# Per-token-tile completion semaphores for the expert scatter and gather DMAs, and a reordering of the router's exponential and the interleaved score-maxima steps on ScalarE and VectorE

A Trainium2 kernel in raw Bass, reviewed for correctness before it was run.

## The reference

~~~python
import numpy as np
import jax
import jax.numpy as jnp
def _softmax(x, axis=-1):
    return jax.nn.softmax(x, axis=axis)
def _gelu(x):
    return jax.nn.gelu(x, approximate=True)
def _silu(x):
    return jax.nn.silu(x)
def _sigmoid(x):
    return jax.nn.sigmoid(x)
def _layernorm(x, axis=-1, eps=1e-05):
    m = jnp.mean(x, axis=axis, keepdims=True)
    v = jnp.var(x, axis=axis, keepdims=True)
    return (x - m) / jnp.sqrt(v + eps)
def _scatter_add(tgt, idx, src, axis=0):
    return tgt.at[idx].add(src)
def _segment_sum(src, seg, n):
    return jax.ops.segment_sum(src, seg, n)
kernel_name = 'mk_prb_d2_jaxref_r8_426ccc'
def setup_inputs(seed: int=0):
    np.random.seed(seed)
    _w = jnp.asarray
    def _L0_attn_setup():
        import jax, jax.numpy as jnp
        import numpy as np
        D_MODEL = 128
        NUM_HEADS = 16
        HEAD_DIM = D_MODEL // NUM_HEADS
        key = jax.random.key(seed)
        k1, k2, k3, k4 = jax.random.split(key, 4)
        x = jax.random.normal(k1, (4, 256, D_MODEL), dtype=jnp.float32)
        w_qkv = jax.random.normal(k2, (D_MODEL, 3 * D_MODEL), dtype=jnp.float32) * (1.0 / np.sqrt(D_MODEL))
        w_out = jax.random.normal(k3, (D_MODEL, D_MODEL), dtype=jnp.float32) * (1.0 / np.sqrt(D_MODEL))
        b_out = jax.random.normal(k4, (D_MODEL,), dtype=jnp.float32) * 0.01
        return {'x': x, 'w_qkv': w_qkv, 'w_out': w_out, 'b_out': b_out}
    _L0_attn_in = _L0_attn_setup()
    def _L0_ffn_setup():
        import jax, jax.numpy as jnp
        import numpy as np
        BLOCK = 16
        _GRID = jnp.array([0.0, 0.5, 1.0, 1.5, 2.0, 3.0, 4.0, 6.0], dtype=jnp.float32)
        _MID = jnp.array([0.25, 0.75, 1.25, 1.75, 2.5, 3.5, 5.0], dtype=jnp.float32)
        def fp4_quant_dequant(x):
            shape = x.shape
            xb = x.reshape(shape[:-1] + (shape[-1] // BLOCK, BLOCK))
            scale = jnp.max(jnp.abs(xb), axis=-1, keepdims=True) / 6.0
            scale = jnp.maximum(scale, jnp.float32(1e-12))
            xn = xb / scale
            idx = jnp.searchsorted(_MID, jnp.abs(xn))
            q = _GRID[idx] * jnp.sign(xn) * scale
            return q.reshape(shape)
        def fp4_linear(x, w):
            xq = fp4_quant_dequant(x)
            wq = fp4_quant_dequant(w)
            return jnp.einsum('bsk,nk->bsn', xq, wq)
        key = jax.random.key(seed)
        k1, k2, k3, k4 = jax.random.split(key, 4)
        H, I = (128, 352)
        x = jax.random.normal(k1, (4, 512, H), dtype=jnp.float32)
        w_gate = jax.random.normal(k2, (I, H), dtype=jnp.float32) * 0.02
        w_up = jax.random.normal(k3, (I, H), dtype=jnp.float32) * 0.02
        w_down = jax.random.normal(k4, (H, I), dtype=jnp.float32) * 0.02
        return {'x': x, 'w_gate': w_gate, 'w_up': w_up, 'w_down': w_down}
    _L0_ffn_in = _L0_ffn_setup()
    def _L1_attn_setup():
        import jax, jax.numpy as jnp
        import numpy as np
        import math
        D_MODEL = 128
        NUM_HEADS = 16
        D_K = D_MODEL // NUM_HEADS
        B, S = (2, 256)
        def _linear_weight(key, out_f, in_f):
            return jax.random.normal(key, (out_f, in_f), jnp.float32) * math.sqrt(2.0 / in_f)
        key = jax.random.key(seed)
        ks = jax.random.split(key, 5)
        x = jax.random.normal(ks[0], (B, S, D_MODEL), jnp.float32)
        return {'x': x, 'Wq': _linear_weight(ks[1], D_MODEL, D_MODEL), 'bq': jnp.zeros((D_MODEL,), jnp.float32), 'Wk': _linear_weight(ks[2], D_MODEL, D_MODEL), 'bk': jnp.zeros((D_MODEL,), jnp.float32), 'Wv': _linear_weight(ks[3], D_MODEL, D_MODEL), 'bv': jnp.zeros((D_MODEL,), jnp.float32), 'Wo': _linear_weight(ks[4], D_MODEL, D_MODEL), 'bo': jnp.zeros((D_MODEL,), jnp.float32)}
    _L1_attn_in = _L1_attn_setup()
    def _L1_ffn_setup():
        import jax, jax.numpy as jnp
        import numpy as np
        B, T, C = (2, 64, 128)
        I = 512
        E = 8
        K = 2
        key = jax.random.key(seed)
        ks = jax.random.split(key, 8)
        s = 0.02
        return {'x': jax.random.normal(ks[0], (B, T, C), jnp.float32), 'Wr1': jax.random.normal(ks[1], (C, C // 4), jnp.float32) * s, 'br1': jnp.zeros((C // 4,), jnp.float32), 'Wr2': jax.random.normal(ks[2], (C // 4, E), jnp.float32) * s, 'br2': jnp.zeros((E,), jnp.float32), 'Ws1': jax.random.normal(ks[3], (C, I), jnp.float32) * s, 'bs1': jnp.zeros((I,), jnp.float32), 'Ws2': jax.random.normal(ks[4], (I, C), jnp.float32) * s, 'bs2': jnp.zeros((C,), jnp.float32), 'We1': jax.random.normal(ks[5], (E, C, I), jnp.float32) * s, 'be1': jnp.zeros((E, I), jnp.float32), 'We2': jax.random.normal(ks[6], (E, I, C), jnp.float32) * s, 'be2': jnp.zeros((E, C), jnp.float32)}
    _L1_ffn_in = _L1_ffn_setup()
    _d = {'L0_attn_x': _L0_attn_in['x'], 'L0_attn_w_qkv': _L0_attn_in['w_qkv'], 'L0_attn_w_out': _L0_attn_in['w_out'], 'L0_attn_b_out': _L0_attn_in['b_out'], 'L0_ffn_w_gate': _L0_ffn_in['w_gate'], 'L0_ffn_w_up': _L0_ffn_in['w_up'], 'L0_ffn_w_down': _L0_ffn_in['w_down'], 'L1_attn_Wq': _L1_attn_in['Wq'], 'L1_attn_bq': _L1_attn_in['bq'], 'L1_attn_Wk': _L1_attn_in['Wk'], 'L1_attn_bk': _L1_attn_in['bk'], 'L1_attn_Wv': _L1_attn_in['Wv'], 'L1_attn_bv': _L1_attn_in['bv'], 'L1_attn_Wo': _L1_attn_in['Wo'], 'L1_attn_bo': _L1_attn_in['bo'], 'L1_ffn_Wr1': _L1_ffn_in['Wr1'], 'L1_ffn_br1': _L1_ffn_in['br1'], 'L1_ffn_Wr2': _L1_ffn_in['Wr2'], 'L1_ffn_br2': _L1_ffn_in['br2'], 'L1_ffn_Ws1': _L1_ffn_in['Ws1'], 'L1_ffn_bs1': _L1_ffn_in['bs1'], 'L1_ffn_Ws2': _L1_ffn_in['Ws2'], 'L1_ffn_bs2': _L1_ffn_in['bs2'], 'L1_ffn_We1': _L1_ffn_in['We1'], 'L1_ffn_be1': _L1_ffn_in['be1'], 'L1_ffn_We2': _L1_ffn_in['We2'], 'L1_ffn_be2': _L1_ffn_in['be2']}
    _x0 = _d['L0_attn_x']
    _d['L0_attn_x'] = jax.random.normal(jax.random.fold_in(jax.random.key(seed), 1), (8, 512, 128), dtype=_x0.dtype)
    del _x0
    return _d
def reference(L0_attn_x, L0_attn_w_qkv, L0_attn_w_out, L0_attn_b_out, L0_ffn_w_gate, L0_ffn_w_up, L0_ffn_w_down, L1_attn_Wq, L1_attn_bq, L1_attn_Wk, L1_attn_bk, L1_attn_Wv, L1_attn_bv, L1_attn_Wo, L1_attn_bo, L1_ffn_Wr1, L1_ffn_br1, L1_ffn_Wr2, L1_ffn_br2, L1_ffn_Ws1, L1_ffn_bs1, L1_ffn_Ws2, L1_ffn_bs2, L1_ffn_We1, L1_ffn_be1, L1_ffn_We2, L1_ffn_be2):
    def _L0_attn_ref(x, w_qkv, w_out, b_out):
        import jax, jax.numpy as jnp
        import numpy as np
        D_MODEL = 128
        NUM_HEADS = 16
        HEAD_DIM = D_MODEL // NUM_HEADS
        B, T, C = x.shape
        qkv = (x @ w_qkv).reshape(B, T, 3, NUM_HEADS, HEAD_DIM)
        q, k, v = (qkv[:, :, 0], qkv[:, :, 1], qkv[:, :, 2])
        scores = jnp.einsum('bthd,bshd->bhts', q, k) / np.sqrt(HEAD_DIM).astype(np.float32)
        weights = jax.nn.softmax(scores, axis=-1)
        attn = jnp.einsum('bhts,bshd->bthd', weights, v).reshape(B, T, C)
        return attn @ w_out + b_out
    def _L0_ffn_ref(x, w_gate, w_up, w_down):
        import jax, jax.numpy as jnp
        import numpy as np
        BLOCK = 16
        _GRID = jnp.array([0.0, 0.5, 1.0, 1.5, 2.0, 3.0, 4.0, 6.0], dtype=jnp.float32)
        _MID = jnp.array([0.25, 0.75, 1.25, 1.75, 2.5, 3.5, 5.0], dtype=jnp.float32)
        def fp4_quant_dequant(x):
            shape = x.shape
            xb = x.reshape(shape[:-1] + (shape[-1] // BLOCK, BLOCK))
            scale = jnp.max(jnp.abs(xb), axis=-1, keepdims=True) / 6.0
            scale = jnp.maximum(scale, jnp.float32(1e-12))
            xn = xb / scale
            idx = jnp.searchsorted(_MID, jnp.abs(xn))
            q = _GRID[idx] * jnp.sign(xn) * scale
            return q.reshape(shape)
        def fp4_linear(x, w):
            xq = fp4_quant_dequant(x)
            wq = fp4_quant_dequant(w)
            return jnp.einsum('bsk,nk->bsn', xq, wq)
        gate = fp4_linear(x, w_gate)
        y = fp4_linear(x, w_up)
        h = jax.nn.silu(gate) * y
        return fp4_linear(h, w_down)
    def _L1_attn_ref(x, Wq, bq, Wk, bk, Wv, bv, Wo, bo):
        import jax, jax.numpy as jnp
        import numpy as np
        import math
        D_MODEL = 128
        NUM_HEADS = 16
        D_K = D_MODEL // NUM_HEADS
        B, S = (2, 256)
        def _linear_weight(key, out_f, in_f):
            return jax.random.normal(key, (out_f, in_f), jnp.float32) * math.sqrt(2.0 / in_f)
        b, s, _ = x.shape
        q = jnp.einsum('bsd,ed->bse', x, Wq) + bq
        k = jnp.einsum('bsd,ed->bse', x, Wk) + bk
        v = jnp.einsum('bsd,ed->bse', x, Wv) + bv
        q = q.reshape(b, s, NUM_HEADS, D_K).transpose(0, 2, 1, 3)
        k = k.reshape(b, s, NUM_HEADS, D_K).transpose(0, 2, 1, 3)
        v = v.reshape(b, s, NUM_HEADS, D_K).transpose(0, 2, 1, 3)
        scores = jnp.einsum('bhqd,bhkd->bhqk', q, k) / math.sqrt(D_K)
        attn = jax.nn.softmax(scores, axis=-1)
        out = jnp.einsum('bhqk,bhkd->bhqd', attn, v)
        out = out.transpose(0, 2, 1, 3).reshape(b, s, D_MODEL)
        return jnp.einsum('bsd,ed->bse', out, Wo) + bo
    def _L1_ffn_ref(x, Wr1, br1, Wr2, br2, Ws1, bs1, Ws2, bs2, We1, be1, We2, be2):
        import jax, jax.numpy as jnp
        import numpy as np
        B, T, C = (2, 64, 128)
        I = 512
        E = 8
        K = 2
        Bb, Tt, Cc = x.shape
        xf = x.reshape(-1, Cc)
        logits = jax.nn.relu(xf @ Wr1 + br1) @ Wr2 + br2
        gates = jax.nn.softmax(logits, axis=-1)
        tg, ti = jax.lax.top_k(gates, K)
        tg = jax.nn.softmax(tg / K, axis=-1)
        out = jax.nn.silu(xf @ Ws1 + bs1) @ Ws2 + bs2
        for e in range(E):
            h = jax.nn.silu(xf @ We1[e] + be1[e]) @ We2[e] + be2[e]
            w = jnp.sum(tg * (ti == e), axis=-1)
            out = out + w[:, None] * h
        return out.reshape(Bb, Tt, Cc)
    x = L0_attn_x
    xn = _layernorm(x, axis=-1)
    x = x + _L0_attn_ref(xn, L0_attn_w_qkv, L0_attn_w_out, L0_attn_b_out) + _L0_ffn_ref(xn, L0_ffn_w_gate, L0_ffn_w_up, L0_ffn_w_down)
    xn = _layernorm(x, axis=-1)
    x = x + _L1_attn_ref(xn, L1_attn_Wq, L1_attn_bq, L1_attn_Wk, L1_attn_bk, L1_attn_Wv, L1_attn_bv, L1_attn_Wo, L1_attn_bo) + _L1_ffn_ref(xn, L1_ffn_Wr1, L1_ffn_br1, L1_ffn_Wr2, L1_ffn_br2, L1_ffn_Ws1, L1_ffn_bs1, L1_ffn_Ws2, L1_ffn_bs2, L1_ffn_We1, L1_ffn_be1, L1_ffn_We2, L1_ffn_be2)
    return x
_drawn_inputs = setup_inputs
def setup_inputs(seed=0):
    import zlib
    import numpy as np
    out = dict(_drawn_inputs(seed))
    spreads = {'L1_attn_bq': (0.0, 0.1),
     'L1_attn_bk': (0.0, 2.0),
     'L1_attn_bv': (0.0, 0.1),
     'L1_attn_bo': (0.0, 0.1),
     'L1_ffn_br1': (0.0, 0.364),
     'L1_ffn_br2': (0.0, 0.1),
     'L1_ffn_bs1': (0.0, 0.468),
     'L1_ffn_bs2': (0.0, 0.1),
     'L1_ffn_be1': (0.0, 0.603),
     'L1_ffn_be2': (0.0, 0.1)}
    factors = {'L0_ffn_w_gate': 4.069,
     'L0_ffn_w_up': 3.968,
     'L0_ffn_w_down': 4.007,
     'L0_attn_b_out': 3.401}
    for name, (base, spread) in spreads.items():
        noise = np.random.default_rng([zlib.crc32(name.encode()), seed]).standard_normal(out[name].shape)
        drawn = base * np.exp(spread * noise) if base else spread * noise
        out[name] = jnp.asarray(drawn.astype(out[name].dtype))
    for name, factor in factors.items():
        out[name] = (out[name] * factor).astype(out[name].dtype)
    return out
~~~

## The kernel before

This version passed the check below.

Parts that the change does not touch are left out, as marked.

~~~python
import concourse.bass as bass
from concourse import mybir
from concourse.alu_op_type import AluOpType as ALU
from contextlib import ExitStack
FP32 = mybir.dt.float32
BF16 = mybir.dt.bfloat16
I32 = mybir.dt.int32
U32 = mybir.dt.uint32
ACT = mybir.ActivationFunctionType
AX = mybir.AxisListType
P = 128
B, T = 8, 512
NT = T // P
NH, HD = 16, 8
NP = 3
NQK = NP * NP - 1
HALF = NQK * HD
VW = HD + 1
HG = 4
NG = NH // HG
NB = NG // 2
F0 = 352
FC = [(0, 128), (128, 128), (256, 96)]
QB = 16
NE, FE = 9, 512
NX = NE - 1
EC = FE // P
NTILE = (2 * T + NX * (P - 1)) // P
TG = 4
NTG = (NTILE + TG - 1) // TG
NW = 4
WROW = FE + EC + FE
EPS = 1e-5
SCALE = 1.0 / float(HD) ** 0.5
NRING, NACC, NMX = 2, 2, 2
NEX = 3
NPAIR = NH * NT // 2
SLOTS = NG * NT
LEAD = 3
XT_SLOT, QK_SLOT, HT_SLOT = 6, 8, 12
M0_SLOT = 13
M1_TILE = NTILE - 2
COMBINE_SLOT = SLOTS - 3
# ... lines 44 to 46 left out
ROUND = 1.5 * 2.0 ** 30
TWO_ONES = 1.0 + 127 * 2.0 ** -16
# ... lines 49 to 58 left out
class Ring:
    def __init__(self, banks, ahead, turn, last):
        self.banks = banks
        self.uses = {"ahead": ahead, "turn": turn, "last": last}
        self.index = {part: {name: n for n, name in enumerate(names)} for part, names in self.uses.items()}
    def count(self, part, bank, until=None):
        n = len(self.uses[part]) if until is None else until
        return len(range(bank, n, self.banks))
    def at(self, part, it, name):
# ... lines 68 to 90 left out
def ring_uses():
# ... lines 92 to 95 left out
    def turn(last):
# ... lines 97 to 103 left out
        for i in range(NTILE):
            if i == M1_TILE:
                r += ["m1"]
            r += [("Ht", i)]
            if i % TG == TG - 2 and i // TG + 1 < NTG:
                r += [("X", i // TG + 1)]
        for k in range(SLOTS):
# ... lines 111 to 129 left out
    acc = [("pv", 0, n) for n in range(NB)]
    acc += ["o", "mb"] + [("O", g) for g in range(NTG)] + [("pv", 1, n) for n in range(NB)]
    return (Ring(NRING, ahead, turn(False), turn(True)), Ring(NACC, [], acc, acc),
            Ring(NMX, [("M", 0, pair) for pair in range(NPAIR)] + lead(), pairs(False), pairs(True)))
def two_layers(nc, x, w_qkv, w_out0, b_out0, w_gate, w_up, w_down, wqT, wkT, wvT, woT, bq, bk, bv, bo,
               wr1, br1, wr2, br2, w1, b1, w2, b2, wx, scratch, rest, x_sorted, o_sorted, out):
    ring, accs, mxs = ring_uses()
    ctx = ExitStack()
    with ctx:
        def sb(name, shape, dt=FP32):
            return ctx.enter_context(nc.sbuf_tensor(name, shape, dt))
        def sem(name):
            return ctx.enter_context(nc.semaphore(name))
# ... lines 143 to 163 left out
        x_sb = sb("x_sb", [P, NT, P])
        xn = [sb("xn0", [P, NT, P]), sb("xn1", [P, NT, P])]
        xnT = [sb("xnT0", [P, T]), sb("xnT1", [P, T])]
        stats = sb("stats", [P, NT, 6])
# ... lines 168 to 188 left out
        NQ = T // QB
        amax, qsc, qrs = sb("amax", [P, NQ]), sb("qsc", [P, NQ]), sb("qrs", [P, NQ])
        r1_sb = sb("r1_sb", [32, T])
        lg, lsort, le = sb("lg", [P, NT, 8]), sb("lsort", [P, NT, 8]), sb("le", [P, NT, 8])
        lidx, lidxf = sb("lidx", [P, NT, 8], U32), sb("lidxf", [P, NT, 8])
        gsum, gpair, e2, tg = sb("gsum", [P, NT]), sb("gpair", [P, NT, 2]), sb("e2", [P, NT]), sb("tg", [P, NT, 2])
# ... lines 195 to 197 left out
        place, place_b = sb("place", [P, NT, NX]), sb("place_b", [P, NT, NX])
        slot_f, slot = sb("slot_f", [P, 2, NT]), sb("slot", [P, 2, NT], U32)
        starts_by, tile_row = sb("starts_by", [P, NTILE, NX - 1]), sb("tile_row", [P, NTILE])
        wx_row = sb("wx_row", [P, NTILE], U32)
        xs = sb("xs", [P, NTILE, P])
        xsT = sb("xsT", [P, 2, TG * P])
        moe = xs[:, 0:2 * NT, :].rearrange("p (n t) c -> p n t c", n=2)
        w9 = sb("w9", [P, NT, NE])
        w9T = r1_sb[0:NE, :]
        rb = [ctx.enter_context(nc.psum_tensor(f"ring{i}", [P, 512], FP32)) for i in range(NRING)]
        acc = [ctx.enter_context(nc.psum_tensor(f"sums{i}", [P, 512], FP32)) for i in range(NACC)]
        mx = [ctx.enter_context(nc.psum_tensor(f"mx{i}", [P, 2, 512], FP32)) for i in range(NMX)]
        ring_full = [sem(f"ring_full{i}") for i in range(NRING)]
        ring_free = [sem(f"ring_free{i}") for i in range(NRING)]
        acc_free = [sem(f"acc_free{i}") for i in range(NACC)]
        mx_full = [sem(f"mx_full{i}") for i in range(NMX)]
        mx_free = [sem(f"mx_free{i}") for i in range(NMX)]
        weights_in, fp4_in = sem("weights_in"), sem("fp4_in")
        qkv0_in = sem("qkv0_in")
        consts_set, vec_set = sem("consts_set"), sem("vec_set")
        fp4_done, ones_set = sem("fp4_done"), sem("ones_set")
        x_in, x_used = sem("x_in"), sem("x_used")
        var_ready = [sem("var_ready0"), sem("var_ready1")]
        rstd_ready = [sem("rstd_ready0"), sem("rstd_ready1")]
        xn_ready = [sem("xn_ready0"), sem("xn_ready1")]
        res_ready = sem("res_ready")
        qk_split, p3_ready = sem("qk_split"), sem("p3_ready")
        scratch_out = sem("scratch_out")
        stack_in = [[sem(f"stack_in{l}_{hp}") for hp in range(NH // 2)] for l in range(2)]
        rest_in = [sem("rest_in0"), sem("rest_in1")]
        nm_row_in = [sem("nm_row_in0"), sem("nm_row_in1")]
        low_rows_in = sem("low_rows_in")
        pv_done = sem("pv_done")
        xq_ready, h_ready = sem("xq_ready"), sem("h_ready")
        lgd_ready, le_ready, gd_ready, e2_ready = sem("lgd_ready"), sem("le_ready"), sem("gd_ready"), sem("e2_ready")
        w9_ready = sem("w9_ready")
        mb_done, o_done = sem("mb_done"), sem("o_done")
        route_consts, xs_zero = sem("route_consts"), sem("xs_zero")
        choice_ready, slots_ready = sem("choice_ready"), sem("slots_ready")
        xs_out, xs_in = sem("xs_out"), [sem(f"xs_in{g}") for g in range(NTG)]
        wx_in = [sem(f"wx_in{i}") for i in range(NW)]
        tile_done, os_out, moe_in = sem("tile_done"), sem("os_out"), sem("moe_in")
        macc_free = sem("macc_free")
        N_WEIGHT_DMAS, N_FP4_DMAS, N_STORES, N_STACK, N_ROWS = 17, 7, 16 * 8, 16 * 4, 16 * 4
        def wait(eng, s, value):
            if type(value) is not int or value > 0:
                eng.wait_ge(s, value)
        def nth(l, b):
            if l == 0:
                return b * 2 if type(b) is not int or b > 0 else 1
            return b * 2 + 2 if type(b) is int and b == B - 1 else b * 2 + 3
        def read_out(eng, part, it, name):
            bank, before = ring.at(part, it, name)
            eng.wait_ge(ring_free[bank], before + 1)
        def pair_read_out(eng, part, it, name):
            bank, before = mxs.at(part, it, name)
            eng.wait_ge(mx_free[bank], before + 1)
        def sums_read_out(eng, part, it, name):
            bank, before = accs.at(part, it, name)
            eng.wait_ge(acc_free[bank], before + 2)
        def slots_before(l, b):
            return b * (2 * SLOTS) + l * SLOTS
        def ex_buffer(l, k):
            return (2 + k + (1 - l) * SLOTS) % NEX
        block = ctx.enter_context(nc.Block())
        x_rows, out_rows = x.rearrange("b t c -> (b t) c"), out.rearrange("b t c -> (b t) c")
        @block.sync
        def _(sp):
            for dst, src in [(x_sb[:, :, :], None), (wqkv_sb[:, :], w_qkv), (wo_sb[0][:, :], w_out0), (wo_sb[1][:, :], woT),
                             (bo_sb[0][:, :], b_out0.partition_broadcast(P)),
                             (wq1_sb[:, :], wqT), (wk1_sb[:, :], wkT), (wv1_sb[:, :], wvT),
                             (bqk_sb[:, 0:1], bq.rearrange("(p a) -> p a", a=1)),
                             (bqk_sb[:, 1:2], bk.rearrange("(p a) -> p a", a=1)),
                             (bv_sb[:, :], bv.partition_broadcast(P)),
                             (wr1_sb[:, :], wr1), (br1_sb[:, :], br1.rearrange("(p a) -> p a", a=1)),
                             (wr2_sb[:, :], wr2), (br2_sb[:, :], br2.partition_broadcast(P)),
                             (b1_sb[:, :], b1), (b2_sb[:, :], b2)]:
                if src is None:
                    sp.dma_start(dst, x[0].rearrange("(t p) c -> p t c", p=P)).then_inc(x_in, 16)
                elif src is w_qkv:
# ... lines 278 to 290 left out
            def load_x(values):
                used, row = values
                sp.wait_ge(x_used, used)
                sp.wait_ge(xn_ready[0], used)
                sp.dma_start(x_sb[:, :, :], x_rows[bass.ds(row, T), :].rearrange("(t p) c -> p t c", p=P)).then_inc(x_in, 16)
            def stack_values(l, b):
                return fixed(nth(l, b)), fixed(nth(l, b) * N_STORES)
# ... lines 298 to 363 left out
        def _(pool):
# ... lines 365 to 387 left out
                pool.wait_ge(qk_split, nth(l, b))
                for m in range(2):
                    last = pool.tensor_tensor(parts[:, 2, m, :], qk_f[:, m, :], parts[:, 1, m, :], ALU.subtract)
                last.then_inc(p3_ready, 1)
            def route_constants():
                pool.memset(ones[:, :], 1.0).then_inc(route_consts, 1)
                pool.memset(earlier[:, :], 1.0).then_inc(route_consts, 1)
                pool.memset(below[:, :, :], 1.0).then_inc(route_consts, 1)
                pool.memset(xs[:, :, :], 0.0).then_inc(route_consts, 1)
                pool.iota(tile_start[:, :], pattern=[[P, NTILE]], base=0, channel_multiplier=0,
                          allow_small_or_imprecise_dtypes=True).then_inc(route_consts, 1)
                pool.iota(row[:, :], pattern=[[0, 1]], base=0, channel_multiplier=1,
                          allow_small_or_imprecise_dtypes=True).then_inc(route_consts, 1)
                pool.wait_ge(route_consts, 6)
                pool.affine_select(out=earlier[:, :], in_=earlier[:, :], compare_op=ALU.is_gt, fill=0.0,
                                   base=0, pattern=[[1, P]], channel_multiplier=-1).then_inc(route_consts, 1)
                pool.affine_select(out=below[:, :, :], in_=below[:, :, :], compare_op=ALU.is_gt, fill=0.0,
                                   base=0, pattern=[[1, NX], [-1, NX]], channel_multiplier=0).then_inc(route_consts, 1)
                pool.dma_start(x_sorted.rearrange("(i p) c -> p i c", p=P), xs[:, :, :]).then_inc(xs_zero, 16)
            def fetch_weights(it, i):
                n = it * NTILE + i
                if n >= NW:
                    pool.wait_ge(tile_done, n - NW + 1)
                pool.indirect_dma_start(wx_sb[n % NW][:, :], None, wx, bass.IndirectOffsetOnAxis(ap=wx_row[:, i:i + 1], axis=0)).then_inc(wx_in[n % NW], 16)
            def store_tiles(part, it, g):
                bank, before = accs.at(part, it, ("O", g))
                pool.wait_ge(acc_free[bank], before + 2)
                tiles = tiles_of_group(g)
                rows = o_sorted[tiles.start * P:tiles.stop * P, :].rearrange("(i p) c -> p i c", p=P)
                pool.dma_start(rows, xs[:, tiles.start:tiles.stop, :]).then_inc(os_out, 16)
            def experts(part, it):
                pool.wait_ge(slots_ready, it + 1)
                for n in range(2):
                    for t in range(NT):
                        pool.indirect_dma_start(x_sorted, bass.IndirectOffsetOnAxis(ap=slot[:, n, t:t + 1], axis=0), xn[1][:, t, :], None).then_inc(xs_out, 16)
                fetch_weights(it, 0)
                fetch_weights(it, 1)
                pool.wait_ge(xs_out, (it + 1) * 16 * 2 * NT)
                for g in range(NTG):
                    tiles = tiles_of_group(g)
                    rows = x_sorted[tiles.start * P:tiles.stop * P, :].rearrange("(i p) c -> p i c", p=P)
                    pool.dma_start(xs[:, tiles.start:tiles.stop, :], rows).then_inc(xs_in[g], 16)
                for i in range(2, NTILE):
                    if i >= 2 * TG and i % TG == 0:
                        store_tiles(part, it, i // TG - 2)
                    fetch_weights(it, i)
                store_tiles(part, it, NTG - 2)
                store_tiles(part, it, NTG - 1)
                pool.wait_ge(os_out, (it + 1) * 16 * NTG)
                for n in range(2):
                    for t in range(NT):
                        pool.indirect_dma_start(moe[:, n, t, :], None, o_sorted, bass.IndirectOffsetOnAxis(ap=slot[:, n, t:t + 1], axis=0)).then_inc(moe_in, 16)
            def store_out(part, it):
                read_out(pool, part, it, ("out", 1))
                pool.dma_start(out_rows[bass.ds(it * T, T), :].rearrange("(t p) c -> p t c", p=P), macc[:, :, :]).then_inc(macc_free, 16)
            def set_ones(l):
                for n, (rows, first, value) in enumerate([(qs[l][0:HALF], 1, 0.0), (ks[l][0:32], 1, 0.0),
                                                          (ks[l][32:HALF], 1, TWO_ONES), (ks[l][HALF:HALF + 32], 0, TWO_ONES)]):
                    pool.memset(rows[:, first:NH:2, :].bitcast(FP32), value).then_inc(ones_set, 1)
                    pool.wait_ge(ones_set, l * 4 + n + 1)
            rstd_of(0, 0)
            pool.wait_ge(rstd_ready[0], 1)
            set_ones(0)
            third_part(0, 0)
            pool.wait_ge(p3_ready, 1)
            set_ones(1)
            route_constants()
            pool.wait_ge(xs_zero, 16)
            pool.wait_ge(weights_in, 16 * N_WEIGHT_DMAS)
            residual0(0)
            for it in range(B - 1):
                rstd_of(0, it + 1)
                third_part(0, it + 1)
                rstd_of(1, it)
                residual0(it + 1)
                residual1(it)
                third_part(1, it)
                experts("turn", it)
                store_out("turn", it)
            rstd_of(1, B - 1)
            residual1(B - 1)
            third_part(1, B - 1)
            experts("last", B - 1)
            store_out("last", B - 1)
            pool.wait_ge(macc_free, 16 * B + 16)
        @block.scalar
        def _(act):
# ... lines 475 to 507 left out
            def exponentials(l, part, it, b, k):
                if l == 1 and k == 1:
                    act.wait_ge(o_done, it + 1)
                elif l == 1 and k == 2:
                    act.wait_ge(tile_done, it * NTILE + NTILE)
                elif l == 0 or k >= NEX:
                    buffer_free(l, b, k)
                for i in range(HG // 2):
                    bank, before = mxs.at(part, it, ("E", l, k, i))
                    act.wait_ge(mx_full[bank], before + 1)
                    act.activation(ex[:, ex_buffer(l, k), 2 * i:2 * i + 2, :], mx[bank][:, :, :], ACT.Exp, scale=SCALE).then_inc(mx_free[bank], 1)
            def sorted_tokens(part, it, g):
                copy_out(part, it, ("X", g), xsT[:, g % 2, 0:len(tiles_of_group(g)) * P], width=len(tiles_of_group(g)) * P)
            def tile_silu(part, it, i):
                n = it * NTILE + i
                bank, free = from_ring(part, it, ("Ht", i))
                if n >= TG:
                    act.wait_ge(tile_done, n - TG + 1)
                for c in range(EC):
                    last = act.activation(ex[:, 1, c, i % TG * P:i % TG * P + P], bank[:, c * P:(c + 1) * P], ACT.Silu,
                                          bias=wx_sb[n % NW][:, FE + c:FE + c + 1])
                last.then_inc(free, 1)
            def tiles_out(part, it, g):
                tiles = tiles_of_group(g)
                act.wait_ge(tile_done, it * NTILE + tiles.stop)
                bank = accs.at(part, it, ("O", g))[0]
                act.copy(xs[:, tiles.start:tiles.stop, :].rearrange("p i c -> p (i c)"), acc[bank][:, 0:len(tiles) * P]).then_inc(acc_free[bank], 1)
            def turn(it, part):
                last = part == "last"
                for k in range(LEAD, SLOTS):
                    if k == XT_SLOT + 1 and not last:
                        copy_out(part, it, "xT0", xnT[0][:, :])
                    if k == QK_SLOT + 1 and not last:
                        qk_out(0, part, it, it + 1)
                    if k == HT_SLOT + 1:
                        ffn_hidden(part, it, (0, 1))
                    if k == HT_SLOT + 3:
                        ffn_hidden(part, it, (2,))
                    exponentials(0, part, it, it, k)
                if last:
                    copy_out(part, it, ("aT", 0), attT[:, :])
                    copy_out(part, it, "xT1", xnT[1][:, :])
                else:
                    copy_out(part, it, "xqT", xqT[:, :])
                    values0(part, it)
                    gates(part, it, 0)
                    copy_out(part, it, ("aT", 0), attT[:, :])
                    gates(part, it, 1)
                    gates(part, it, 2)
                    gates(part, it, 3)
                    copy_out(part, it, "xT1", xnT[1][:, :])
                qk_out(1, part, it, it)
                bank, free = from_ring(part, it, "r1")
                act.activation(r1_sb[:, :], bank[0:32, :], ACT.Relu, bias=br1_sb[:, 0:1]).then_inc(free, 1)
                act.wait_ge(pv_done, slots_before(1, it))
                for c in range(EC):
                    bank, free = from_ring(part, it, ("H", c))
                    act.activation(ex[:, 0, c, :], bank[:, :], ACT.Silu, bias=b1_sb[:, c:c + 1]).then_inc(free, 1)
                    if c == 1:
                        act.wait_ge(lgd_ready, it + 1)
                        act.activation(le[:, :, :], le[:, :, :], ACT.Exp).then_inc(le_ready, 1)
                act.wait_ge(gd_ready, it + 1)
                act.activation(e2[:, :], e2[:, :], ACT.Tanh, scale=0.25).then_inc(e2_ready, 1)
                copy_out(part, it, "wT", w9T[:, :], rows=NE)
                sorted_tokens(part, it, 0)
                for i in range(NTILE):
                    tile_silu(part, it, i)
                    if i % TG == TG - 2 and i // TG + 1 < NTG:
                        sorted_tokens(part, it, i // TG + 1)
                    if i % TG == 1 and i >= TG:
                        tiles_out(part, it, i // TG - 1)
                exponentials(1, part, it, it, 0)
                tiles_out(part, it, NTG - 1)
                for k in range(1, SLOTS):
                    exponentials(1, part, it, it, k)
                if not last:
                    exponentials(0, part, it, it + 1, 0)
                    exponentials(0, part, it, it + 1, 1)
                copy_out(part, it, ("aT", 1), attT[:, :])
                if not last:
                    exponentials(0, part, it, it + 1, 2)
            act.wait_ge(consts_set, 1)
            for a, w in ((0, w_gate), (3, w_up)):
                for c, (f, n) in enumerate(FC):
                    act.dma_start(work[0:n, (a + c) * P:(a + c + 1) * P], w[f:f + n, :]).then_inc(fp4_in, 16)
            act.dma_start(work[:, 6 * P:6 * P + F0], w_down).then_inc(fp4_in, 16)
            copy_out("ahead", 0, "xT0", xnT[0][:, :])
            qk_out(0, "ahead", 0, 0)
            values0("ahead", 0)
            for name, dst in (("wg", wgT), ("wu", wuT)):
                copy_out("ahead", 0, name, dst[:, :], width=F0)
            bank, free = from_ring("ahead", 0, "wd")
            act.copy(wdT[:, 0:2, :], bank[:, 0:2 * P].rearrange("p (c n) -> p c n", c=2))
            act.copy(wdT[0:FC[2][1], 2, :], bank[0:FC[2][1], 2 * P:3 * P]).then_inc(free, 1)
            copy_out("ahead", 0, "xqT", xqT[:, :])
# ... lines 603 to 611 left out
        def _(dve):
# ... lines 613 to 616 left out
            def norm_stats(l, b):
# ... lines 618 to 625 left out
                dve.drain()
                dve.tensor_scalar(veps[:, :], mv[:, :, 1], EPS, None, ALU.add).then_inc(var_ready[l], 1)
            def norm_apply(l, b):
                src = x_sb if l == 0 else x1
                dve.wait_ge(rstd_ready[l], b + 1)
                for t in range(NT):
                    last = dve.tensor_scalar(xn[l][:, t, :], src[:, t, :], mv[:, t, 0:1], rstd[:, t:t + 1], ALU.subtract, ALU.mult)
                last.then_inc(xn_ready[l], 1)
            def split_qk(l, part, it, b):
# ... lines 635 to 646 left out
            def quantize(dst, src, n):
# ... lines 648 to 657 left out
                dve.drain()
                dve.tensor_scalar(qrs[:, 0:nb], qrs[:, 0:nb], 1.0 - 2.0 ** -23, None, ALU.mult)
                dve.drain()
                dve.tensor_tensor(d3, s3, each(qrs), ALU.mult)
                dve.drain()
                dve.tensor_scalar(e2d.bitcast(I32), dst.bitcast(I32), 0x7F800000, None, ALU.bitwise_and)
                dve.drain()
                dve.tensor_scalar(e2d, e2d, 1.0, 1.5 * 2.0 ** 22, ALU.max, ALU.mult)
# ... lines 666 to 671 left out
            def quantize_x(b):
                dve.drain()
                quantize(xq[:, :, :].rearrange("p t c -> p (t c)"), xn[0][:, :, :].rearrange("p t c -> p (t c)"), T).then_inc(xq_ready, 1)
            def ffn_up(part, it, t):
                read_out(dve, part, it, ("gate", t))
# ... lines 677 to 720 left out
            def router(part, it):
# ... lines 722 to 727 left out
                dve.drain()
                dve.tensor_tensor(le[:, :, :], lsort[:, :, :], lsort[:, :, 0:1].broadcast_to([P, NT, 8]), ALU.subtract).then_inc(lgd_ready, 1)
            def choose(part, it):
                for t in range(NT):
# ... lines 732 to 740 left out
            def places(part, it):
# ... lines 742 to 744 left out
                dve.drain()
                dve.tensor_scalar(padded[:, :], padded[:, :], ROUND, None, ALU.subtract)
                dve.drain()
                dve.tensor_tensor(padded_below[:, :, :], below[:, :, :], padded[:, :].unsqueeze(1).broadcast_to([P, NX, NX]), ALU.mult)
# ... lines 749 to 764 left out
                dve.tensor_copy(wx_row[:, :], tile_row[:, :])
                dve.drain()
                dve.tensor_copy(slot[:, :, :], slot_f[:, :, :]).then_inc(slots_ready, 1)
            def gate_difference(part, it):
                dve.wait_ge(le_ready, it + 1)
                dve.tensor_reduce(gsum[:, :], le[:, :, :], AX.X, ALU.add)
                dve.drain()
                dve.reciprocal(gsum[:, :], gsum[:, :])
                dve.drain()
                dve.tensor_tensor(gpair[:, :, :], le[:, :, 0:2], gsum[:, :].unsqueeze(2).broadcast_to([P, NT, 2]), ALU.mult)
                dve.drain()
                dve.tensor_tensor(e2[:, :], gpair[:, :, 0], gpair[:, :, 1], ALU.subtract).then_inc(gd_ready, 1)
            def router_weights(part, it):
                dve.wait_ge(e2_ready, it + 1)
                dve.tensor_scalar(tg[:, :, 0], e2[:, :], 0.5, 0.5, ALU.mult, ALU.add)
                dve.tensor_scalar(tg[:, :, 1], e2[:, :], -0.5, 0.5, ALU.mult, ALU.add)
                dve.drain()
                for n, dst in ((0, wa), (1, wb)):
                    dve.tensor_tensor(dst[:, :, :], chosen[:, n, :, :], tg[:, :, n:n + 1].broadcast_to([P, NT, NX]), ALU.mult)
                dve.drain()
                dve.tensor_tensor(w9[:, :, 1:NE], wa[:, :, :], wb[:, :, :], ALU.add).then_inc(w9_ready, 1)
            def add_sums(part, it, name):
                dve.drain()
                m = macc[:, :, :].rearrange("p t c -> p (t c)")
                bank = accs.at(part, it, name)[0]
                dve.tensor_tensor(m, m, acc[bank][:, :], ALU.add).then_inc(acc_free[bank], 1)
            def add_shared(part, it):
                dve.wait_ge(res_ready, it + 1)
                dve.wait_ge(o_done, it + 1)
                add_sums(part, it, "o")
            def add_biases(part, it):
                dve.wait_ge(mb_done, it + 1)
                add_sums(part, it, "mb")
            def add_experts(part, it):
                dve.wait_ge(moe_in, (it + 1) * 16 * 2 * NT)
                for n in range(2):
                    dve.drain()
                    for t in range(NT):
                        dve.scalar_tensor_tensor(macc[:, t, :], moe[:, n, t, :], tg[:, t, n:n + 1], macc[:, t, :], ALU.mult, ALU.add)
                dve.drain()
            def turn(part, it):
                last = part == "last"
                def step_maxima(n):
                    for pair in [] if last else maxima_of_step(n):
                        maxima(0, part, it, pair)
                def hidden(t):
                    quantize(h_sb[:, t, :], h_sb[:, t, :], F0).then_inc(h_ready, 1)
                if not last:
                    norm_stats(0, it + 1)
                hidden(0)
                if not last:
                    norm_apply(0, it + 1)
                hidden(1)
                hidden(2)
                hidden(3)
                if not last:
                    split_qk(0, part, it, it + 1)
                    quantize_x(it + 1)
                sums_out(0, part, it, 0)
                ffn_down(part, it, it)
                sums_out(0, part, it, 1)
                attention_out(0, part, it)
                if not last:
                    ffn_up(part, it, 0)
                    maxima(0, part, it, 0)
                    ffn_up(part, it, 1)
                add_projection(0, part, it)
                dve.drain()
                norm_stats(1, it)
                if not last:
                    ffn_up(part, it, 2)
                norm_apply(1, it)
                if not last:
                    ffn_up(part, it, 3)
                if not last:
                    maxima(0, part, it, 1)
                values1(part, it)
                if not last:
                    for pair in range(2, M0_IN_PROJECTION):
                        maxima(0, part, it, pair)
                split_qk(1, part, it, it)
                router(part, it)
                choose(part, it)
                step_maxima(0)
                places(part, it)
                gate_difference(part, it)
                step_maxima(1)
                router_weights(part, it)
                step_maxima(2)
                add_shared(part, it)
                step_maxima(3)
                step_maxima(4)
                step_maxima(5)
                add_biases(part, it)
                for i in range(NTILE):
                    if i == M1_TILE:
                        max_rows(1, part, it, it)
                    for l, pair in maxima_of_tile(i):
                        if l == 1 or not last:
                            maxima(l, part, it, pair)
                for k in range(SLOTS):
                    if not last:
                        if k == M0_SLOT:
                            max_rows(0, part, it, it + 1)
                        for tile in maxima_of_slot(k):
                            tile_maxima(part, it, *tile)
                    if k == 2 * NT:
                        sums_out(1, part, it, 0)
                    if k == COMBINE_SLOT:
                        add_experts(part, it)
                sums_out(1, part, it, 1)
                attention_out(1, part, it)
                add_projection(1, part, it)
            def quantize_weights(n):
                start, width = n * 3 * P, min(3 * P, 6 * P + F0 - n * 3 * P)
                quantize(work[:, start:start + width], work[:, start:start + width], width).then_inc(fp4_done, 1)
            for l in range(2):
                dve.memset(vs[l][:, :, :, :], 0.0)
            dve.drain()
            for l in range(2):
                dve.memset(vs[l][:, :, :, VW + HD:2 * VW], 1.0)
            for bank in range(NACC):
                dve.memset(acc[bank][:, :], 0.0).then_inc(acc_free[bank], 1)
# ... lines 888 to 914 left out
        def _(pe):
# ... lines 916 to 932 left out
            def norm0(part, it, b):
                pe.wait_ge(xn_ready[0], b + 1)
                transpose_tiles(part, it, "xT0", lambda t: xn[0][:, t, :])
            def qk0(part, it):
                read_out(pe, part, it, "xT0")
# ... lines 938 to 1074 left out
            def sorted_tokens(part, it, g):
                pe.wait_ge(xs_in[g], (it + 1) * 16)
                bank, full = to_ring(part, it, ("X", g))
                for i in tiles_of_group(g):
# ... lines 1079 to 1090 left out
            def tile_out(part, it, i):
# ... lines 1092 to 1096 left out
                for c in range(EC):
                    last = pe.matmul(acc[bank][:, i % TG * P:i % TG * P + P], ex[:, 1, c, i % TG * P:i % TG * P + P],
                                     wx_sb[n % NW][:, FE + EC + c * P:FE + EC + (c + 1) * P], start=c == 0, stop=c == EC - 1)
                last.then_inc(tile_done, 1)
            def turn(part, it):
                last_turn = part == "last"
# ... lines 1103 to 1129 left out
                pe.wait_ge(xn_ready[1], it + 1)
                transpose_tiles(part, it, "xT1", lambda t: xn[1][:, t, :])
                for pair in [] if last_turn else range(NT - 1, M0_IN_PROJECTION):
                    maxima(0, part, it, it + 1, pair)
# ... lines 1134 to 1140 left out
                token_product(part, it, "lg", r1_sb, wr2_sb[:, :], width=8)
                def step_maxima(n):
                    for pair in [] if last_turn else maxima_of_step(n):
                        maxima(0, part, it, it + 1, pair)
                shared_hidden(part, it, 1)
                step_maxima(0)
                shared_hidden(part, it, 2)
                shared_hidden(part, it, 3)
                ranks(part, it)
                step_maxima(1)
                shared_out(part, it, 0)
                shared_out(part, it, 1)
                step_maxima(2)
                shared_out(part, it, 2)
                shared_out(part, it, 3)
                step_maxima(3)
                pe.wait_ge(w9_ready, it + 1)
                transpose_tiles(part, it, "wT", lambda t: w9[:, t, :], cols=NE)
                step_maxima(4)
                output_biases(part, it)
                step_maxima(5)
                sorted_tokens(part, it, 0)
                for i in range(NTILE):
# ... lines 1164 to 1167 left out
                    for l, pair in pairs[:2]:
                        maxima(l, part, it, it if l else it + 1, pair)
                    if i % TG == TG - 2 and i // TG + 1 < NTG:
                        sorted_tokens(part, it, i // TG + 1)
                    if i >= 1:
# ... lines 1173 to 1238 left out
def kernel(**inputs):
# ... lines 1240 to 1244 left out
    arrays = {
# ... lines 1246 to 1253 left out
        "wx": np.concatenate([a("L1_ffn_We1"), a("L1_ffn_be1").reshape(NX, EC, P).transpose(0, 2, 1),
                              a("L1_ffn_We2").reshape(NX, EC, P, P).transpose(0, 2, 1, 3).reshape(NX, P, FE)], axis=2).reshape(NX * P, WROW),
        "b2": np.concatenate([a("L1_ffn_bs2")[None], a("L1_ffn_be2")]),
    }
    arrays = {name: np.ascontiguousarray(v) for name, v in arrays.items()}
    nc = bacc.Bacc("TRN2", target_bir_lowering=False, num_devices=1)
    args = {name: nc.dram_tensor(name, v.shape, FP32, kind="ExternalInput").ap() for name, v in arrays.items()}
    scratch = nc.dram_tensor("scratch", (2, 2, NH, HALF, T), BF16, kind="Internal").ap()
    rest = nc.dram_tensor("rest", (2, 2, NH, HD, T), BF16, kind="Internal").ap()
    out = nc.dram_tensor("out", (B, T, P), FP32, kind="ExternalOutput").ap()
    x_sorted = nc.dram_tensor("x_sorted", (NTILE * P, P), FP32, kind="Internal").ap()
    o_sorted = nc.dram_tensor("o_sorted", (NTILE * P, P), FP32, kind="Internal").ap()
    two_layers(nc, **args, scratch=scratch, rest=rest, x_sorted=x_sorted, o_sorted=o_sorted, out=out)
    r = run_bass_kernel_spmd(nc, [arrays], core_ids=[0])
    return r.results[0]["out"]
~~~

## The change

The indirect DMAs that scatter normalised tokens into `x_sorted` and gather expert outputs into `moe` get one semaphore per token tile instead of one shared semaphore. GpSimd waits for a tile's first transfer before it issues the second on the same semaphore, so each has at most one transfer in flight. On ScalarE the router's `Exp` now follows all four shared-expert `Silu` chunks, so that the last two chunks no longer stand behind ScalarE's wait for `lgd_ready`. On VectorE `step_maxima(1)` and `step_maxima(2)` each move one place earlier, filling the waits for `le_ready` and `e2_ready`.

~~~diff
--- before.py
+++ after.py
@@ -233,11 +233,12 @@
         w9_ready = sem("w9_ready")
         mb_done, o_done = sem("mb_done"), sem("o_done")
         route_consts, xs_zero = sem("route_consts"), sem("xs_zero")
         choice_ready, slots_ready = sem("choice_ready"), sem("slots_ready")
-        xs_out, xs_in = sem("xs_out"), [sem(f"xs_in{g}") for g in range(NTG)]
+        xs_out, xs_in = [sem(f"xs_out{t}") for t in range(NT)], [sem(f"xs_in{g}") for g in range(NTG)]
         wx_in = [sem(f"wx_in{i}") for i in range(NW)]
-        tile_done, os_out, moe_in = sem("tile_done"), sem("os_out"), sem("moe_in")
+        tile_done, os_out = sem("tile_done"), sem("os_out")
+        moe_in = [sem(f"moe_in{t}") for t in range(NT)]
         macc_free = sem("macc_free")
         N_WEIGHT_DMAS, N_FP4_DMAS, N_STORES, N_STACK, N_ROWS = 17, 7, 16 * 8, 16 * 4, 16 * 4
         def wait(eng, s, value):
             if type(value) is not int or value > 0:
@@ -418,12 +419,15 @@
             def experts(part, it):
                 pool.wait_ge(slots_ready, it + 1)
                 for n in range(2):
                     for t in range(NT):
-                        pool.indirect_dma_start(x_sorted, bass.IndirectOffsetOnAxis(ap=slot[:, n, t:t + 1], axis=0), xn[1][:, t, :], None).then_inc(xs_out, 16)
+                        if n == 1:
+                            pool.wait_ge(xs_out[t], 16 * (it * 2 + 1))
+                        pool.indirect_dma_start(x_sorted, bass.IndirectOffsetOnAxis(ap=slot[:, n, t:t + 1], axis=0), xn[1][:, t, :], None).then_inc(xs_out[t], 16)
                 fetch_weights(it, 0)
                 fetch_weights(it, 1)
-                pool.wait_ge(xs_out, (it + 1) * 16 * 2 * NT)
+                for t in range(NT):
+                    pool.wait_ge(xs_out[t], 16 * (it * 2 + 2))
                 for g in range(NTG):
                     tiles = tiles_of_group(g)
                     rows = x_sorted[tiles.start * P:tiles.stop * P, :].rearrange("(i p) c -> p i c", p=P)
                     pool.dma_start(xs[:, tiles.start:tiles.stop, :], rows).then_inc(xs_in[g], 16)
@@ -435,9 +439,11 @@
                 store_tiles(part, it, NTG - 1)
                 pool.wait_ge(os_out, (it + 1) * 16 * NTG)
                 for n in range(2):
                     for t in range(NT):
-                        pool.indirect_dma_start(moe[:, n, t, :], None, o_sorted, bass.IndirectOffsetOnAxis(ap=slot[:, n, t:t + 1], axis=0)).then_inc(moe_in, 16)
+                        if n == 1:
+                            pool.wait_ge(moe_in[t], 16 * (it * 2 + 1))
+                        pool.indirect_dma_start(moe[:, n, t, :], None, o_sorted, bass.IndirectOffsetOnAxis(ap=slot[:, n, t:t + 1], axis=0)).then_inc(moe_in[t], 16)
             def store_out(part, it):
                 read_out(pool, part, it, ("out", 1))
                 pool.dma_start(out_rows[bass.ds(it * T, T), :].rearrange("(t p) c -> p t c", p=P), macc[:, :, :]).then_inc(macc_free, 16)
             def set_ones(l):
@@ -562,11 +568,10 @@
                 act.wait_ge(pv_done, slots_before(1, it))
                 for c in range(EC):
                     bank, free = from_ring(part, it, ("H", c))
                     act.activation(ex[:, 0, c, :], bank[:, :], ACT.Silu, bias=b1_sb[:, c:c + 1]).then_inc(free, 1)
-                    if c == 1:
-                        act.wait_ge(lgd_ready, it + 1)
-                        act.activation(le[:, :, :], le[:, :, :], ACT.Exp).then_inc(le_ready, 1)
+                act.wait_ge(lgd_ready, it + 1)
+                act.activation(le[:, :, :], le[:, :, :], ACT.Exp).then_inc(le_ready, 1)
                 act.wait_ge(gd_ready, it + 1)
                 act.activation(e2[:, :], e2[:, :], ACT.Tanh, scale=0.25).then_inc(e2_ready, 1)
                 copy_out(part, it, "wT", w9T[:, :], rows=NE)
                 sorted_tokens(part, it, 0)
@@ -795,9 +800,10 @@
             def add_biases(part, it):
                 dve.wait_ge(mb_done, it + 1)
                 add_sums(part, it, "mb")
             def add_experts(part, it):
-                dve.wait_ge(moe_in, (it + 1) * 16 * 2 * NT)
+                for t in range(NT):
+                    dve.wait_ge(moe_in[t], 16 * (it * 2 + 2))
                 for n in range(2):
                     dve.drain()
                     for t in range(NT):
                         dve.scalar_tensor_tensor(macc[:, t, :], moe[:, n, t, :], tg[:, t, n:n + 1], macc[:, t, :], ALU.mult, ALU.add)
@@ -846,12 +852,12 @@
                 router(part, it)
                 choose(part, it)
                 step_maxima(0)
                 places(part, it)
+                step_maxima(1)
                 gate_difference(part, it)
-                step_maxima(1)
+                step_maxima(2)
                 router_weights(part, it)
-                step_maxima(2)
                 add_shared(part, it)
                 step_maxima(3)
                 step_maxima(4)
                 step_maxima(5)
~~~

## The check

The check is the build for the chip, then a run in the instruction-level simulator with its race detector on. The run must end, and the outputs must be finite and agree with the reference within bounds. The ways it can end:

A. it passes
B. a data race: two accesses to the same memory (SBUF, PSUM or DRAM) that nothing orders, a PSUM bank conflict among them
C. a semaphore race: a wait that different increments can meet, or an increment or clear that is not ordered with a wait and can change what the wait sees
D. deadlock or hang: instructions wait on each other for ever, whether the build finds the cycle, the simulator stops, or the run times out
E. NaN or inf turns up in an output or on the way
F. wrong values: finite, but they differ from the reference by more than the check allows
G. a read of memory that was never written or still holds another tile's data, or an access out of bounds
H. the build refuses the kernel: no space, an operand or instruction that the hardware rules do not allow, or a check of the builder such as low-precision accumulation
I. the chip stops the program with an error

## The review, before the run

**Scatter semaphores.** Only GpSimd issues on and waits for `xs_out[t]`. Each trip adds 32 to each one: 16 for n=0 and 16 for n=1.
- At trip `it`, the n=1 branch waits for `16 * (it * 2 + 1)`. At that point exactly 2·it+1 transfers have been issued on that semaphore, so only the full count can meet the wait.
- The closing loop waits for `16 * (it * 2 + 2)` on all four. All eight scatters have therefore landed before the `xs_in[g]` loads read `x_sorted`.
- For it=0 the values are 16 then 32, and for it=7 they are 240 then 256. Nothing is left in flight for the next trip's n=0.

**Gather semaphores.** The counts on `moe_in[t]` are the same. GpSimd waits for the odd multiple and VectorE waits for `16 * (it * 2 + 2)` on every t before it reads `moe`.
- GpSimd never waits for the n=1 gather itself. The next trip's n=0 gather sits behind `pool.wait_ge(slots_ready, it + 1)`. VectorE raises that in the next `places`, after `add_experts` has waited on all four, so no increment of trip it+1 can meet a wait of trip it.
- The same chain protects `slot`, and `xs` under its alias `moe`.
- The source `xn[1]` is covered as before: scatters finish before `xs_in`, which precedes the expert tiles and the rest of the turn.

**Semaphore budget.** Six are added. The visible declarations come to about 83, against 256 in hardware.

**ScalarE order.** `Exp` on `le` now waits for `lgd_ready` after H3.
- The H2 and H3 products on the matrix engine need ring banks freed by `router` or by earlier `Silu` calls, and `step_maxima(0)`. None of these needs `le_ready`.
- `from_ring` still orders each PSUM read. `pv_done` still guards the writes to `ex[:, 0, c, :]`.
- `w9T` aliases `r1_sb`. Its write by the `wT` copy still follows `lgd_ready`, which follows the matrix product that read `r1_sb`.

**VectorE order against the matrix engine.** This is where a cycle could appear, so each wait is traced.
- `places` needs `ranks`, which needs `choose` and the H2 read. None of these depends on the moved `Exp`.
- `step_maxima(1)` on VectorE needs the matrix engine's step 1, issued straight after `ranks`. It no longer stands behind `le_ready`.
- `gate_difference` needs `Exp`, which needs H3 and `lgd_ready`. Both come earlier.
- `step_maxima(2)` now precedes `router_weights`. The matrix engine issues step 2 after `shared_out` 0 and 1, which need H0 and H1, as well as H2 and H3, and a freed sums bank. It reaches `pe.wait_ge(w9_ready, it + 1)` only after step 3, so step 2 never waits for `w9`.
- Step 3 on the matrix engine may need `mx` banks freed by VectorE's steps 2 and 3. Before its step 3, VectorE needs `e2_ready` (ScalarE, from `gd_ready`), `res_ready` (GpSimd) and `o_done` (`shared_out` 3). All three are reachable without `w9`.
- Pair order is unchanged on both engines, so the `mx` counts still agree.

**VectorE same-engine hazards.** The step bodies and the router code use different buffers as far as shown. `router_weights` still drains between `tg`, `wa`/`wb` and `w9`. `add_sums` opens with a drain, so `router_weights` directly before `add_shared` is safe. In the last turn the steps are empty and the sequence is the old one.

**Numerics.** No formula changes. `Exp` still works on the same `le` in place, and `gate_difference` still waits for `le_ready`.

**Least trusted.** Omitted code could still use `xs_out` or `moe_in` as a single semaphore, which would fail at build. `16 * (it * 2 + 2)` on VectorE also puts the constant on the left, which matters only if `it` there is a runtime expression; GpSimd's `it` is a Python int. The new step 2 position comes next, resting on the unseen `maxima_of_step`, though the trace holds for any number of pairs.

A 90%, B 2%, C 2%, D 3%, E 0.5%, F 0.5%, G 0.5%, H 1%, I 0.5%

Forecast: A.

## The result

The version passed the check. It also gave the right result on a Trainium2 chip.

## An earlier try

An earlier version of this change failed with a semaphore race:

~~~text
SemaphoreRace: Pool (I-1059) waits for semaphore $164 xs_out >= 16, which can be met by Pool (I-1050) (incremented it to 16) and also by Pool (I-1056) (incremented it to 48): on hardware the wait may pass after either.
~~~

From that version to this one:

~~~diff
--- before.py
+++ after.py
@@ -23,19 +23,18 @@
 FC = [(0, 128), (128, 128), (256, 96)]
 QB = 16
 NE, FE = 9, 512
 NX = NE - 1
 EC = FE // P
 NTILE = (2 * T + NX * (P - 1)) // P
 TG = 4
 NTG = (NTILE + TG - 1) // TG
 NW = 4
-IN_FLIGHT = 3
 WROW = FE + EC + FE
 EPS = 1e-5
 SCALE = 1.0 / float(HD) ** 0.5
 NRING, NACC, NMX = 2, 2, 2
 NEX = 3
 NPAIR = NH * NT // 2
 SLOTS = NG * NT
 LEAD = 3
 XT_SLOT, QK_SLOT, HT_SLOT = 6, 8, 12
@@ -229,21 +228,22 @@
         nm_row_in = [sem("nm_row_in0"), sem("nm_row_in1")]
         low_rows_in = sem("low_rows_in")
         pv_done = sem("pv_done")
         xq_ready, h_ready = sem("xq_ready"), sem("h_ready")
         lgd_ready, le_ready, gd_ready, e2_ready = sem("lgd_ready"), sem("le_ready"), sem("gd_ready"), sem("e2_ready")
         w9_ready = sem("w9_ready")
         mb_done, o_done = sem("mb_done"), sem("o_done")
         route_consts, xs_zero = sem("route_consts"), sem("xs_zero")
         choice_ready, slots_ready = sem("choice_ready"), sem("slots_ready")
-        xs_out, xs_in = sem("xs_out"), [sem(f"xs_in{g}") for g in range(NTG)]
+        xs_out, xs_in = [sem(f"xs_out{t}") for t in range(NT)], [sem(f"xs_in{g}") for g in range(NTG)]
         wx_in = [sem(f"wx_in{i}") for i in range(NW)]
-        tile_done, os_out, moe_in = sem("tile_done"), sem("os_out"), sem("moe_in")
+        tile_done, os_out = sem("tile_done"), sem("os_out")
+        moe_in = [sem(f"moe_in{t}") for t in range(NT)]
         macc_free = sem("macc_free")
         N_WEIGHT_DMAS, N_FP4_DMAS, N_STORES, N_STACK, N_ROWS = 17, 7, 16 * 8, 16 * 4, 16 * 4
         def wait(eng, s, value):
             if type(value) is not int or value > 0:
                 eng.wait_ge(s, value)
         def nth(l, b):
             if l == 0:
                 return b * 2 if type(b) is not int or b > 0 else 1
             return b * 2 + 2 if type(b) is int and b == B - 1 else b * 2 + 3
@@ -414,40 +414,41 @@
                 bank, before = accs.at(part, it, ("O", g))
                 pool.wait_ge(acc_free[bank], before + 2)
                 tiles = tiles_of_group(g)
                 rows = o_sorted[tiles.start * P:tiles.stop * P, :].rearrange("(i p) c -> p i c", p=P)
                 pool.dma_start(rows, xs[:, tiles.start:tiles.stop, :]).then_inc(os_out, 16)
             def experts(part, it):
                 pool.wait_ge(slots_ready, it + 1)
                 for n in range(2):
                     for t in range(NT):
-                        if n * NT + t >= IN_FLIGHT:
-                            pool.wait_ge(xs_out, 16 * (it * 2 * NT + n * NT + t - IN_FLIGHT + 1))
-                        pool.indirect_dma_start(x_sorted, bass.IndirectOffsetOnAxis(ap=slot[:, n, t:t + 1], axis=0), xn[1][:, t, :], None).then_inc(xs_out, 16)
+                        if n == 1:
+                            pool.wait_ge(xs_out[t], 16 * (it * 2 + 1))
+                        pool.indirect_dma_start(x_sorted, bass.IndirectOffsetOnAxis(ap=slot[:, n, t:t + 1], axis=0), xn[1][:, t, :], None).then_inc(xs_out[t], 16)
                 fetch_weights(it, 0)
                 fetch_weights(it, 1)
-                pool.wait_ge(xs_out, (it + 1) * 16 * 2 * NT)
+                for t in range(NT):
+                    pool.wait_ge(xs_out[t], 16 * (it * 2 + 2))
                 for g in range(NTG):
                     tiles = tiles_of_group(g)
                     rows = x_sorted[tiles.start * P:tiles.stop * P, :].rearrange("(i p) c -> p i c", p=P)
                     pool.dma_start(xs[:, tiles.start:tiles.stop, :], rows).then_inc(xs_in[g], 16)
                 for i in range(2, NTILE):
                     if i >= 2 * TG and i % TG == 0:
                         store_tiles(part, it, i // TG - 2)
                     fetch_weights(it, i)
                 store_tiles(part, it, NTG - 2)
                 store_tiles(part, it, NTG - 1)
                 pool.wait_ge(os_out, (it + 1) * 16 * NTG)
                 for n in range(2):
                     for t in range(NT):
-                        if n * NT + t >= IN_FLIGHT:
-                            pool.wait_ge(moe_in, 16 * (it * 2 * NT + n * NT + t - IN_FLIGHT + 1))
-                        pool.indirect_dma_start(moe[:, n, t, :], None, o_sorted, bass.IndirectOffsetOnAxis(ap=slot[:, n, t:t + 1], axis=0)).then_inc(moe_in, 16)
+                        if n == 1:
+                            pool.wait_ge(moe_in[t], 16 * (it * 2 + 1))
+                        pool.indirect_dma_start(moe[:, n, t, :], None, o_sorted, bass.IndirectOffsetOnAxis(ap=slot[:, n, t:t + 1], axis=0)).then_inc(moe_in[t], 16)
             def store_out(part, it):
                 read_out(pool, part, it, ("out", 1))
                 pool.dma_start(out_rows[bass.ds(it * T, T), :].rearrange("(t p) c -> p t c", p=P), macc[:, :, :]).then_inc(macc_free, 16)
             def set_ones(l):
                 for n, (rows, first, value) in enumerate([(qs[l][0:HALF], 1, 0.0), (ks[l][0:32], 1, 0.0),
                                                           (ks[l][32:HALF], 1, TWO_ONES), (ks[l][HALF:HALF + 32], 0, TWO_ONES)]):
                     pool.memset(rows[:, first:NH:2, :].bitcast(FP32), value).then_inc(ones_set, 1)
                     pool.wait_ge(ones_set, l * 4 + n + 1)
             rstd_of(0, 0)
@@ -794,19 +795,20 @@
                 dve.tensor_tensor(m, m, acc[bank][:, :], ALU.add).then_inc(acc_free[bank], 1)
             def add_shared(part, it):
                 dve.wait_ge(res_ready, it + 1)
                 dve.wait_ge(o_done, it + 1)
                 add_sums(part, it, "o")
             def add_biases(part, it):
                 dve.wait_ge(mb_done, it + 1)
                 add_sums(part, it, "mb")
             def add_experts(part, it):
-                dve.wait_ge(moe_in, (it + 1) * 16 * 2 * NT)
+                for t in range(NT):
+                    dve.wait_ge(moe_in[t], 16 * (it * 2 + 2))
                 for n in range(2):
                     dve.drain()
                     for t in range(NT):
                         dve.scalar_tensor_tensor(macc[:, t, :], moe[:, n, t, :], tg[:, t, n:n + 1], macc[:, t, :], ALU.mult, ALU.add)
                 dve.drain()
             def turn(part, it):
                 last = part == "last"
                 def step_maxima(n):
                     for pair in [] if last else maxima_of_step(n):
~~~

## Why

**Scatter count, where the earlier try failed.** That try kept one `xs_out`, allowed three transfers in flight, and waited for `16 * (it * 2 * NT + n * NT + t - IN_FLIGHT + 1)`. With NT = 4 this is 16 only at it = 0, n = 0, t = 3, which is the fourth scatter. By then three scatters had been issued on the semaphore, worth 16, 32 and 48. The tool reported that the wait for 16 could be met by I-1050, which took it to 16, and also by I-1056, which took it to 48.

The total was not the trouble. The version before the change also shared one `xs_out`, with up to eight scatters in flight, and it passed. It waited only for `(it + 1) * 16 * 2 * NT`, a count that needs all of them. A shared semaphore fails when a partial count has to name one particular transfer while later ones, issued without a wait for it, are already in flight.

The Trainium skill's page "DMA: Bandwidth & Descriptors" gives the chip's side. A DMA's engines post their increments separately, so a later DMA's early increments can fill the count for an earlier one.

**Why it is sound now.** At trip `it`, n = 1, the semaphore `xs_out[t]` has had 2·it + 1 transfers issued, and `pool.wait_ge(xs_out[t], 16 * (it * 2 + 1))` needs them all. The values are 16 and 32 at it = 0, and 240 and 256 at it = 7. The closing loop over all four t holds back the `xs_in[g]` loads from `x_sorted`. A closing wait on only `xs_out[0]` would leave the other three tiles' n = 1 scatters unordered with those loads (not run).

**Gather.** Within a trip GpSimd waits on `moe_in[t]` for the n = 0 transfer but not for the n = 1 transfer. VectorE does, in `add_experts`, with `dve.wait_ge(moe_in[t], 16 * (it * 2 + 2))` for every t. The next trip's n = 0 gather is issued after `pool.wait_ge(slots_ready, it + 1)`. VectorE raises that semaphore in `places` of that next trip, later in its program than the previous `add_experts`. So there is never more than one transfer in flight on a `moe_in[t]`. The same chain keeps the next trip's loads off `xs` while VectorE still reads it as `moe`.

**ScalarE and VectorE order.** ScalarE reads H0 to H3, then waits for `lgd_ready` and runs `Exp`. VectorE runs `router`, `choose`, step 0, `places`, step 1, `gate_difference`, step 2, `router_weights`, `add_shared`, step 3. The matrix engine issues step 0, `shared_hidden` 2 and 3, `ranks`, step 1, `shared_out` 0 and 1, step 2, `shared_out` 2 and 3, step 3, and only then `pe.wait_ge(w9_ready, it + 1)`. Steps 1 and 2 of a turn therefore do not stand behind that turn's wait for `w9_ready`.

A slip two steps further would close a cycle, if step 4 holds any pairs, which the printed parts do not show. On the matrix engine the wait for `w9_ready` comes before step 4. With VectorE's step 4 placed before `router_weights`, VectorE would wait for step 4's scores while the matrix engine waited for `w9_ready`, raised in `router_weights` (not run).

**Not settled.** The diff from the earlier try leaves the reordering alone, so that try already had it. Its report came at the first scatters, so it says nothing about the reordering or about `moe_in`. Of the runs, the passing check and the chip run cover those. The bodies of `maxima`, `maxima_of_step`, `shared_out` and `ranks` are left out, so the cycle argument rests on visible call order plus the pass. No timing is shown.

## On a chip

The version gave the right result on a Trainium2 chip, but one run shows only the DMA completion orders that happened in it. For these scatters and gathers the other orders are covered by the code, which keeps at most one transfer in flight on each `xs_out[t]` and `moe_in[t]`, and by the DMA page's rule that only a transfer's full count means its data has landed.

## The review in hindsight

The forecast was right. The step that decided it was the count of transfers issued at each wait: "exactly 2·it+1 transfers have been issued on that semaphore, so only the full count can meet the wait". That test separates this version from the earlier try, whose wait for 16 stood behind three issued transfers.

The second good step was noticing that GpSimd does not wait on `moe_in[t]` for the n = 1 gather before the next trip's n = 0 gather, and finding the chain through `add_experts`, `places` and `slots_ready` that does the work.

One real flaw is small. The review states as fact that `shared_out` 0 and 1 "need H0 and H1", although that body is left out. Nothing depended on it, since all four `Silu` chunks precede `Exp` on ScalarE.

## What to carry to other kernels

When a wait is added in the middle of a stream of DMAs, count the transfers that can have been issued on that semaphore before the wait passes, including those of an issuing engine that runs ahead of the waiter. If the awaited value is less than 16 times that number and the later transfers are issued without a wait or anything else that orders them after the counted ones, a later transfer may help to meet it; one semaphore per transfer in flight, a wait for the full total, or a wait for the counted transfers before the later ones are issued cures this. Where a semaphore stays shared, check that each wait is for the total of all transfers that can have been issued by then, or that those it leaves out are issued only after a wait for the counted ones. When the issuing engine does not itself wait for the last transfer, find the other engine's wait and the signal that carries it back before the next issue.
